# A change to a kernel

A Trainium2 kernel in Tile for eight cores. Each change is traced through the code before it is run; then its result is given, and at the end why.

## The inputs

From the reference program:

~~~python
kernel_name = 'mk_macaron_d1_jaxref_r8_591c04'
~~~

The reference program's inputs, by name, type and shape, before any split over the cores:

~~~text
L0_attn_x: bfloat16 [4, 512, 128]
L0_attn_Wa: bfloat16 [128, 16]
L0_attn_ba: bfloat16 [16]
L0_attn_We: bfloat16 [128, 16]
L0_attn_be: bfloat16 [16]
L0_attn_Wi: bfloat16 [128, 128]
L0_attn_Wo: bfloat16 [128, 128]
L0_attn_Wv: bfloat16 [128, 128]
L0_attn_Wout: bfloat16 [128, 128]
L0_attn_chi: bfloat16 [16]
L0_attn_beta_p: bfloat16 [16]
L0_attn_iv_p: bfloat16 [16]
L0_attn_ov_p: bfloat16 [16]
L0_ffn_gate_w: bfloat16 [128, 8]
L0_ffn_Wg: bfloat16 [8, 128, 256]
L0_ffn_Wu: bfloat16 [8, 128, 256]
L0_ffn_Wd: bfloat16 [8, 256, 128]
~~~

## The kernel

This version passes the check below.

~~~python
from contextlib import ExitStack
import ml_dtypes
import numpy as np
import concourse.bass as bass
import concourse.tile as tile
from concourse import mybir
from concourse.libnrt import (
    PhysicalAddress,
    get_dma_mask_from_physical,
    logical_to_physical_core_id,
    TRN2_NUM_CORES_PER_NODE as NODE,
)
BF = mybir.dt.bfloat16
F16 = mybir.dt.float16
F32 = mybir.dt.float32
ALU = mybir.AluOpType
AF = mybir.ActivationFunctionType
AX = mybir.AxisListType.X
N_ROUNDS = 5
STEP = [16.0 ** -(r + 1) for r in range(N_ROUNDS)]
SAFE = 64.0
def input_shard_spec():
    return {"L0_attn_x": (("core_a", "core_b"), None, None)}
def _consts():
    p = np.arange(128)
    j = p % 16
    c32 = np.zeros((128, 17), np.float32)
    c32[:, 0] = j * STEP[0]
    c32[p, 1 + p // 8] = 1.0
    c16 = np.zeros((128, 2, 128), np.float16)
    for i in p:
        c16[i, 0, i ^ 4] = -1.0 if i % 8 < 4 else 1.0
    c16[p, 1, p // 8] = 1.0
    cbf = np.zeros((128, 512 + 8 * N_ROUNDS), np.float32)
    for r in range(N_ROUNDS):
        for k in p[j > 0]:
            cbf[k, 512 + 8 * r + k // 16] = STEP[r]
        if r + 1 < N_ROUNDS:
            for k in p:
                for m in range(k - k % 16, k - k % 16 + 16):
                    first = -(m % 16) * STEP[1] if r == 0 else 15 * (m % 16) * STEP[r + 1]
                    cbf[k, 128 * r + m] = -STEP[r] if k % 16 else first
    return c32, c16, cbf.astype(ml_dtypes.bfloat16)
def kernel(tc, ins, outs):
    nc = tc.nc
    out = outs[0]
    V, S, T, G = nc.vector, nc.scalar, nc.tensor, nc.gpsimd
    ET = mybir.EngineType
    def route(arm, rank):
        node = arm.logical - arm.logical % 8
        pd = logical_to_physical_core_id((node + rank) % NODE, arm.node_id_4, trn_type="TRN2")
        pa = PhysicalAddress.from_phys(pd, node_id=arm.node_id_4)
        return pa, get_dma_mask_from_physical(arm.pa.phys, pd)
    def peer_send(cc, dst, src, sem):
        n = None
        for arm in tc.SwitchCoreId([ET.Pool], n=4 * NODE):
            pa, mask = route(arm, arm.logical % 8 ^ 1)
            k = bin(mask).count("1")
            assert n in (None, k)
            n = k
            cc.remote_dma(dst, src, remote_sem=sem, pid=pa.pnc, routing_id=pa.rid, dma_engine_mask=mask)
        cc.wait_inc(sem, n, acquire=[dst])
    c32_np, c16_np, cbf_np = _consts()
    c32_d = nc.inline_tensor(c32_np, name="c32")
    cbf_d = nc.inline_tensor(cbf_np, name="cbf")
    c16_d = nc.inline_tensor(c16_np, name="c16")
    with (
        tc.sbuf_pool(name="const", bufs=1) as cp,
        tc.sbuf_pool(name="work", bufs=1) as wp,
        tc.sbuf_pool(name="rot", bufs=3) as rp,
        tc.sbuf_pool(name="probs", bufs=8) as pp,
        tc.psum_pool(name="psB", bufs=1) as pB,
        tc.psum_pool(name="psM", bufs=2) as pM,
        ExitStack() as phase,
    ):
        wrm = cp.tile([128, 512], BF, name="wrm")
        V.memset(wrm[:], 0.0)
        xb = cp.tile([128, 4, 128], BF, name="xb")
        S.preload_act_table_set("natural_log_exp_and_others")
        onesb = cp.tile([128, 128], BF, name="onesb")
        G.memset(onesb[:], 1.0)
        idb = cp.tile([128, 128], BF, name="idb")
        G.affine_select(out=idb[:], in_=onesb[:], pattern=[[-1, 128]], compare_op=ALU.is_equal, fill=0.0,
                        base=0, channel_multiplier=1)
        id16 = cp.tile([128, 128], F16, name="id16")
        G.tensor_copy(id16[:], idb[:])
        id16 = id16[:]
        id32 = cp.tile([128, 128], F32, name="id32")
        G.tensor_copy(id32[:], idb[:])
        id32 = id32[:]
        for arm in tc.SwitchCoreId([ET.SP], n=4 * NODE):
            halves = ins["L0_attn_x"][0].rearrange("(h p c) d -> p h c d", h=2, c=2)
            if arm.logical % 2:
                halves = halves[:, ::-1]
            nc.sync.dma_start(out=xb[:].rearrange("p (h c) d -> p h c d", h=2), in_=halves)
        gwb = cp.tile([128, 8], BF, name="gwb")
        nc.sync.dma_start(out=gwb[:], in_=ins["L0_ffn_gate_w"][:, :])
        c32 = cp.tile([128, 17], F32, name="c32s")
        c16 = cp.tile([128, 2, 128], F16, name="c16s")
        cbf = cp.tile([128, 512 + 8 * N_ROUNDS], BF, name="cbfs")
        wg = cp.tile([128, 8, 256], BF, name="wg")
        wu = cp.tile([128, 8, 256], BF, name="wu")
        wd = cp.tile([128, 8, 2, 128], BF, name="wd")
        def load_experts(q):
            es = slice(4 * q, 4 * q + 4)
            nc.sync.dma_start(out=wg[:, es], in_=ins["L0_ffn_Wg"][es].rearrange("e d i -> d e i"))
            nc.sync.dma_start(out=wu[:, es], in_=ins["L0_ffn_Wu"][es].rearrange("e d i -> d e i"))
            nc.sync.dma_start(out=wd[:, es], in_=ins["L0_ffn_Wd"][es].rearrange("e (p h) d -> p e h d", h=2))
        load_experts(0)
        nc.scalar.dma_start(out=c32[:], in_=c32_d[:, :])
        nc.scalar.dma_start(out=c16[:], in_=c16_d[:, :, :])
        prm = cp.tile([128, 4], BF, name="prm")
        for i, nm in enumerate(["L0_attn_beta_p", "L0_attn_iv_p", "L0_attn_ov_p", "L0_attn_chi"]):
            src = ins[nm][:].unsqueeze(1).unsqueeze(2).to_broadcast([16, 8, 1])
            nc.sync.dma_start(out=prm[:, i : i + 1], in_=src)
        nc.sync.dma_start(out=cbf[:], in_=cbf_d[:, :])
        load_experts(1)
        wqk = cp.tile([128, 2, 128], BF, name="wqk")
        nc.sync.dma_start(out=wqk[:, 0], in_=ins["L0_attn_Wi"][:, :])
        nc.sync.dma_start(out=wqk[:, 1], in_=ins["L0_attn_Wo"][:, :])
        wv = cp.tile([128, 160], BF, name="wv")
        nc.sync.dma_start(out=wv[:, 0:128], in_=ins["L0_attn_Wv"][:, :])
        nc.sync.dma_start(out=wv[:, 128:144], in_=ins["L0_attn_We"][:, :])
        nc.sync.dma_start(out=wv[:, 144:160], in_=ins["L0_attn_Wa"][:, :])
        wo = cp.tile([128, 128], BF, name="wo")
        nc.sync.dma_start(out=wo[:], in_=ins["L0_attn_Wout"][:, :])
        bias = cp.tile([128, 32], BF, name="bias")
        nc.sync.dma_start(out=bias[:, 0:16], in_=ins["L0_attn_be"][:].unsqueeze(0).to_broadcast([128, 16]))
        nc.sync.dma_start(out=bias[:, 16:32], in_=ins["L0_attn_ba"][:].unsqueeze(0).to_broadcast([128, 16]))
        ones32 = cp.tile([16, 1], F32, name="ones32")
        G.memset(ones32[:], 1.0)
        cen = cp.tile([128, 2, 8], BF, name="cen")
        eps = cp.tile([128, 1], F32, name="eps")
        G.memset(eps[:], 1e-5)
        va = [wp.tile([128, 2, 16, 10], F16, name=f"va{i}") for i in range(2)]
        for i in range(2):
            G.memset(va[i][:, :, :, 9:10], 1.0)
        affo = wp.tile([128, 2, 8], F32, name="affo")
        xTo = wp.tile([128, 256], F16, name="xTo")
        gath = wp.tile([128, 8, 256], BF, name="gath")
        for q in range(4):
            V.memzero(gath[:, 2 * q : 2 * q + 2])
        with tc.collective(
            replica_groups=[list(range(8))],
            shared_outs=[affo[:], xTo[:], gath[:]],
            sems=5,
        ) as cc, tc.manual_schedule(engines={ET.PE, ET.Activation, ET.DVE, ET.Pool}):
            def warm(n, cols=256):
                if not n:
                    return
                wps = pB.tile([128, 512], F32, name="wps", tag="at")
                for _ in range(n):
                    T.matmul(wps[:, 0:cols], lhsT=wrm[:, 0:128], rhs=wrm[:, 0:cols], start=True, stop=True)
            def warm2(n, cols):
                wps = pM.tile([128, 512], F32, name="wps", tag="m")
                for _ in range(n):
                    T.matmul(wps[:, 0:cols], lhsT=wrm[:, 0:128], rhs=wrm[:, 0:cols], start=True, stop=True)
            warm(4, 512)
            def bf16_parts(x, nm):
                parts = [wp.tile([128, 2, 128], BF, name=f"part{i}" + nm) for i in range(2)]
                G.tensor_copy(parts[0][:], x[:])
                G.tensor_tensor(out=parts[1][:], in0=x[:], in1=parts[0][:], op=ALU.subtract)
                return parts
            def rstd(rs, mv):
                S.activation(out=rs, in_=mv, func=AF.Ln, bias=eps[:])
                S.activation(out=rs, in_=rs, func=AF.Exp, scale=-0.5)
            def ffn(pF, x, nt, nm, tail, pads, st=None, xt=None):
                full = nt == 4
                mv = wp.tile([128, nt, 2], F32, name="mv" + nm)
                rs = wp.tile([128, nt], F32, name="rs" + nm)
                n = nt // 2
                if full:
                    xt = wp.tile([128, nt, 128], BF, name="xt" + nm)
                    raws = [pool.tile([128, n, 128], BF, name="raw", tag=tag) for pool, tag in ((pM, "m"), (pB, "y"))]
                lg = pM.tile([128, 512], F32, name="m", tag="m")
                lgv = lg[:, 0 : 8 * nt].rearrange("p (t e) -> p t e", e=8)
                if full:
                    for g in range(2):
                        for t in range(n):
                            T.transpose(raws[g][:, t], x[:, n * g + t], idb[:])
                    st = wp.tile([128, nt, 6], F32, name="st" + nm)
                    for t in range(nt):
                        V.bn_stats(st[:, t], x[:, t])
                    for g in range(2):
                        S.copy(xt[:, n * g : n * g + n], raws[g][:])
                if full:
                    cps = pF.tile([128, 512], F32, name="cps", tag="gu0")
                    T.matmul(cps[:, 0:8], lhsT=onesb[:], rhs=gwb[:], start=True, stop=True)
                for t in range(n):
                    V.bn_aggr(mv[:, t], st[:, t])
                if full:
                    V.tensor_scalar(out=cen[:, 0], in0=cps[:, 0:8], scalar1=-1.0 / 128, scalar2=None, op0=ALU.mult)
                for t in range(n, nt):
                    V.bn_aggr(mv[:, t], st[:, t])
                if full:
                    V.scalar_tensor_tensor(out=cen[:, 1], in0=cps[:, 0:8], scalar=-1.0 / 128, in1=cen[:, 0],
                                           op0=ALU.mult, op1=ALU.subtract)
                warm(*pads[0])
                for t in range(nt):
                    for i, rhs in enumerate((gwb[:], cen[:, 0], cen[:, 1])):
                        T.matmul(lgv[:, t], lhsT=xt[:, t], rhs=rhs, start=(i == 0), stop=(i == 2))
                rstd(rs[:], mv[:, :, 1])
                warm(*pads[1])
                mx = wp.tile([128, nt], F32, name="mx" + nm)
                aff = wp.tile([128, nt, 8], F32, name="aff" + nm)
                rden = wp.tile([128, 4], F32, name="rden" + nm)
                z = wp.tile([128, nt, 8], F32, name="z" + nm)
                V.tensor_reduce(out=mx[:], in_=lgv, op=ALU.max, axis=AX)
                bc = lambda a: a.unsqueeze(2).to_broadcast([128, nt, 8])
                V.tensor_tensor(out=z[:], in0=lgv, in1=bc(mx[:]), op=ALU.subtract)
                V.tensor_tensor(out=z[:], in0=z[:], in1=bc(rs[:]), op=ALU.mult)
                S.activation(out=aff[:], in_=z[:], func=AF.Exp)
                if not full:
                    peer_send(cc, affo[:], aff[:], cc.sems[2])
                S.preload_act_table(AF.Silu)
                xn = wp.tile([128, 2, 128], F16, name="xn" + nm)
                xps = pM.tile([128, 2, 128], F16, name="m", tag="m")
                V.tensor_scalar(out=xn[:, 0], in0=x[:, 0], scalar1=mv[:, 0, 0:1], scalar2=rs[:, 0:1],
                                op0=ALU.subtract, op1=ALU.mult)
                T.transpose(xps[:, 0], xn[:, 0], id16)
                V.tensor_scalar(out=xn[:, 1], in0=x[:, 1], scalar1=mv[:, 1, 0:1], scalar2=rs[:, 1:2],
                                op0=ALU.subtract, op1=ALU.mult)
                T.transpose(xps[:, 1], xn[:, 1], id16)
                warm(*pads[2])
                x16 = wp.tile([128, 2, 128], F16, name="x16" + nm)
                rep = wp.tile([128, 4, 8, 16], F32, name="rep" + nm)
                def norm_rep(eng, src, q, n):
                    eng.tensor_tensor(out=rep[:, q : q + n], in0=src[:, :, 0:8].unsqueeze(3).to_broadcast([128, n, 8, 16]),
                                      in1=rden[:, q : q + n].unsqueeze(2).unsqueeze(3).to_broadcast([128, n, 8, 16]),
                                      op=ALU.mult)
                def norm(src, q, n):
                    V.tensor_reduce(out=rden[:, q : q + n], in_=src[:], op=ALU.add, axis=AX)
                    if q:
                        V.tensor_copy(x16[:], xps[:])
                    V.reciprocal(rden[:, q : q + n], rden[:, q : q + n])
                norm(aff, 0, nt)
                if full:
                    norm_rep(G, aff[:, 3:4], 3, 1)
                    norm_rep(V, aff[:, 0:3], 0, 3)
                    V.tensor_copy(x16[:], xps[:])
                else:
                    norm_rep(G, aff[:], 0, 2)
                    norm(affo, 2, 2)
                    norm_rep(V, affo[:], 2, 2)
                affn = wp.tile([128, 2, 8], F32, name="affn" + nm)
                affh = wp.tile([128, 2, 8], F32, name="affh" + nm)
                y = wp.tile([128, 2, 128, 4], F16, name="y" + nm)
                yw = [wp.tile([128, 2, 128, 2], F16, name=f"yw{q}" + nm) for q in range(2)]
                yw2 = wp.tile([128, 2, 2, 128], F16, name="yw2" + nm)
                yl = [wp.tile([128, 2, 128], F16, name=f"yl{q}" + nm) for q in range(2)]
                gus, yps, hs, sls = {}, {}, {}, {}
                def pe_gu(e, k):
                    if e > 7:
                        return
                    gus[e, k] = pF.tile([128, 2, 256], F32, name="gu", tag=f"gu{k}")
                    for hf in range(2):
                        T.matmul(gus[e, k][:, hf], lhsT=(wg, wu)[k][:, e, hf::2], rhs=x16[:].rearrange("p t n -> p (t n)"),
                                 start=True, stop=True)
                def silu(e):
                    if e > 7:
                        return
                    sls[e] = rp.tile([128, 2, 256], F16, name="sl")
                    S.activation(out=sls[e][:], in_=gus[e, 0][:], func=AF.Silu)
                def mul_h(e, q=slice(0, 2)):
                    if q.start == 0:
                        hs[e] = rp.tile([128, 2, 256], F16, name="h")
                    V.tensor_tensor(out=hs[e][:, q], in0=sls[e][:, q], in1=gus[e, 1][:, q], op=ALU.mult)
                def pe_y(e):
                    if e < 0:
                        return
                    if e % 2 == 0 or e == 7:
                        pool, tag = {0: (pB, "y"), 2: (pM, "m"), 4: (pB, "at"), 6: (pM, "m"), 7: (pF, "gu0")}[e]
                        yps[e] = pool.tile([128, 2, 2, 128], F32, name="yp", tag=tag)
                    yp = yps[e][:, 0] if e > 5 else yps[e - e % 2][:, e % 2]
                    for t in range(2):
                        for hf in range(2):
                            T.matmul(yp[:, t], lhsT=hs[e][:, hf, t * 128 : (t + 1) * 128], rhs=wd[:, e, hf],
                                     start=(hf == 0), stop=(hf == 1))
                def y_out(q, t):
                    S.copy(y[:, t, :, 2 * q : 2 * q + 2].rearrange("p d e -> p e d"), yps[2 * q][:, :, t])
                def y_weigh(eng, q, t):
                    eng.tensor_tensor(out=yw[q][:, t], in0=y[:, t, :, 2 * q : 2 * q + 2],
                                      in1=w16[:, t, 2 * q : 2 * q + 2].unsqueeze(1).to_broadcast([128, 128, 2]), op=ALU.mult)
                def y_scale(t, e):
                    S.activation(out=yw2[:, t, e - 4], in_=yps[4][:, e - 4, t], func=AF.Copy, scale=w[:, t, e : e + 1])
                def y_last(e):
                    V.tensor_tensor(out=yl[e - 6][:], in0=yps[e][:, 0],
                                    in1=w16[:, :, e : e + 1].to_broadcast([128, 2, 128]), op=ALU.mult)
                cnt = wp.tile([128, N_ROUNDS], F32, name="cnt" + nm)
                ind = wp.tile([128, N_ROUNDS], BF, name="ind" + nm)
                thr = wp.tile([128, N_ROUNDS], F32, name="thr" + nm)
                junk = [wp.tile([128, 512], BF, name=f"junk{i}" + nm) for i in range(2)]
                jt = pM.tile([128, 512], F32, name="m", tag="m")
                T.matmul(jt[:, 0:16], lhsT=wrm[:, 0:128], rhs=wrm[:, 0:16], start=True, stop=True)
                mthr, tb = jt[:, 0:1], jt[:, 8:16]
                def count(r):
                    if r == 0:
                        V.tensor_scalar(out=junk[0][:], in0=at[:], scalar1=c32[:, 0:1], scalar2=None, op0=ALU.is_ge, op1=ALU.add,
                                        accum_out=cnt[:, 0:1])
                    else:
                        S.activation(out=junk[1][:], in_=at[:], func=AF.Sign, bias=thr[:, r : r + 1], accum_out=cnt[:, r : r + 1])
                def update(r):
                    V.tensor_scalar(out=ind[:, r : r + 1], in0=cnt[:, r : r + 1], scalar1=-257.0 if r else 127.5, scalar2=None,
                                    op0=ALU.is_ge)
                    if r + 1 < N_ROUNDS:
                        T.matmul(mthr, lhsT=cbf[:, 128 * r : 128 * r + 128], rhs=ind[:, r : r + 1], start=False, stop=True,
                                 skip_group_check=True)
                        V.tensor_copy(thr[:, r + 1 : r + 2], mthr)
                def sums(r):
                    T.matmul(tb, lhsT=ind[:, r : r + 1].to_broadcast([128, 128]), rhs=cbf[:, 512 + 8 * r : 520 + 8 * r],
                             start=False, stop=True, skip_group_check=True)
                w = wp.tile([128, 2, 8], F32, name="w" + nm)
                w16 = wp.tile([128, 2, 8], F16, name="w16" + nm)
                def weights():
                    V.tensor_tensor(out=w[:], in0=affn[:], in1=tb[:, 0:8].unsqueeze(1).to_broadcast([128, 2, 8]), op=ALU.is_ge)
                    G.tensor_tensor(out=w16[:], in0=w[:], in1=affh[:], op=ALU.mult)
                def step(k, mid=lambda: None):
                    for e, half in ((k + 1, 1), (k + 2, 0)) if k == 5 else ((k + 2, 0), (k + 1, 1)):
                        pe_gu(e, half)
                    last = k == N_ROUNDS - 1
                    if last:
                        mul_h(k, slice(0, 1))
                        update(k)
                        sums(k)
                    pe_y(k - 1)
                    mid()
                    silu(k + 2)
                    mul_h(k, slice(1, 2) if last else slice(0, 2))
                def aff_T(t):
                    T.transpose(at[:, t], rep[:, t].rearrange("p e j -> p (e j)"), id32)
                at = pB.tile([128, 4, 128], F32, name="at", tag="at")
                if not full:
                    pe_gu(0, 0)
                for t in range(4):
                    aff_T(t)
                tail(-1)
                if full:
                    pe_gu(0, 0)
                pe_gu(0, 1)
                silu(0)
                pe_gu(1, 0)
                if not full:
                    warm2(4, 256)
                count(0)
                V.tensor_tensor(out=affn[:], in0=aff[:, 0:2, 0:8], in1=rden[:, 0:2].unsqueeze(2).to_broadcast([128, 2, 8]),
                                op=ALU.mult)
                G.tensor_scalar(out=affh[:], in0=affn[:], scalar1=0.5, scalar2=0.0, op0=ALU.mult, op1=ALU.add)
                parts = [x] if full else bf16_parts(x, nm)
                silu(1)
                acc = []
                def start_acc(t):
                    acc.append(pF.tile([128, 128], F32, name="acc", tag=f"gu{t}"))
                    for i, part in enumerate(parts):
                        T.matmul(acc[t][:], lhsT=idb[:], rhs=part[:, t], start=(i == 0), stop=False)
                for k in range(8):
                    if k < N_ROUNDS - 1:
                        update(k)
                        count(k + 1)
                    def mid():
                        if k == 5:
                            y_out(0, 1)
                            weights()
                    step(k, mid)
                    if k < 2 and not full:
                        warm2(4 - 2 * k, 256)
                    if k == N_ROUNDS - 2:
                        for r in range(k + 1):
                            sums(r)
                    if k == 2:
                        y_out(0, 0)
                    if k == 5:
                        y_weigh(G, 0, 0)
                        G.tensor_tensor(out=w[:], in0=w[:], in1=affh[:], op=ALU.mult)
                        y_out(1, 0)
                        y_weigh(G, 0, 1)
                    if k == 6:
                        y_out(1, 1)
                        y_weigh(G, 1, 0)
                        start_acc(0)
                    if k == 7:
                        for t, e in ((0, 4), (1, 4), (0, 5), (1, 5)):
                            y_scale(t, e)
                    tail(k)
                start_acc(1)
                y_weigh(V, 1, 1)
                y_last(6)
                terms = ([(t, yw[0][:, t, :, e]) for t in range(2) for e in range(2)]
                         + [(1, yw[1][:, 1, :, e]) for e in range(2)]
                         + [(0, yw2[:, 0, 0]), (1, yw2[:, 1, 0]), (0, yw2[:, 0, 1])]
                         + [(0, yw[1][:, 0, :, e]) for e in range(2)]
                         + [(t, yl[0][:, t]) for t in range(2)] + [(1, yw2[:, 1, 1])]
                         + [(t, yl[1][:, t]) for t in range(2)])
                for i, (t, term) in enumerate(terms):
                    if i == 4:
                        pe_y(7)
                        y_last(7)
                    T.matmul(acc[t][:], lhsT=id16, rhs=term, start=False, stop=i >= len(terms) - 2)
                return acc
            sg = cp.tile([128, 4], F32, name="sgp")
            gain = cp.tile([128, 1], F32, name="gain")
            ang = cp.tile([128, 2], F32, name="ang")
            cs = cp.tile([128, 2], F32, name="cs")
            rot = cp.tile([128, 2, 128], F16, name="rotm")
            def side(k):
                if k == -1:
                    S.activation(out=sg[:, 0:3], in_=prm[:, 0:3], func=AF.Tanh, scale=0.5)
                    S.activation(out=sg[:, 3:4], in_=prm[:, 3:4], func=AF.Tanh)
                    G.tensor_scalar(out=ang[:, 0:1], in0=sg[:, 0:1], scalar1=-float(np.pi / 2), scalar2=0.0,
                                    op0=ALU.mult, op1=ALU.add)
                    G.tensor_scalar(out=ang[:, 1:2], in0=sg[:, 0:1], scalar1=float(np.pi / 2), scalar2=float(np.pi / 2),
                                    op0=ALU.mult, op1=ALU.add)
                if k == 0:
                    S.activation(out=cs[:], in_=ang[:], func=AF.Sin)
                    G.tensor_scalar(out=sg[:, 1:3], in0=sg[:, 1:3], scalar1=0.5, scalar2=0.5, op0=ALU.mult, op1=ALU.add)
                    G.tensor_mul(gain[:], sg[:, 1:2], sg[:, 2:3])
                    G.tensor_mul(gain[:], gain[:], sg[:, 3:4])
                if k == 1:
                    G.tensor_scalar(out=cs[:], in0=cs[:], scalar1=gain[:], scalar2=0.0, op0=ALU.mult, op1=ALU.add)
                if k in (2, 3):
                    q = k - 2
                    G.tensor_scalar(out=rot[:, q], in0=(c16[:, 0], id16)[q], scalar1=cs[:, 1 - q : 2 - q], scalar2=0.0,
                                    op0=ALU.mult, op1=ALU.add)
                if k == 7:
                    G.tensor_tensor(out=rot[:, 0], in0=rot[:, 0], in1=rot[:, 1], op=ALU.add)
                if k == 7:
                    S.preload_act_table_set("natural_log_exp_and_others")
            pF = phase.enter_context(tc.psum_pool(name="psF", bufs=2))
            acc = ffn(pF, xb, 4, "f1", side, ((3, 256), (6, 256), (0, 256)))
            x1 = wp.tile([128, 2, 128], F32, name="x1")
            st = wp.tile([128, 2, 6], F32, name="sta")
            mv = wp.tile([128, 2, 2], F32, name="mva")
            rs = wp.tile([128, 2], F32, name="rsa")
            xn = wp.tile([128, 2, 128], F16, name="xna")
            xTt = wp.tile([128, 2, 128], F16, name="xTt")
            xT = xTt[:].rearrange("p t n -> p (t n)")
            for t in range(2):
                V.bn_stats(st[:, t], acc[t][:])
            for t in range(2):
                V.bn_aggr(mv[:, t], st[:, t])
            rstd(rs[:], mv[:, :, 1])
            warm(7, 512)
            xps = [pool.tile([128, 128], F16, name="xps", tag=tag) for pool, tag in ((pM, "m"), (pB, "y"))]
            for t in range(2):
                V.tensor_scalar(out=xn[:, t], in0=acc[t][:], scalar1=mv[:, t, 0:1], scalar2=rs[:, t : t + 1],
                                op0=ALU.subtract, op1=ALU.mult)
                T.transpose(xps[t][:], xn[:, t], id16)
                if t == 0:
                    S.copy(x1[:, 1], acc[1][:])
            S.copy(x1[:, 0], acc[0][:])
            S.copy(xTt[:, 0], xps[0][:])
            V.tensor_copy(xTt[:, 1], xps[1][:])
            phase.close()
            pA = phase.enter_context(tc.psum_pool(name="psA", bufs=2))
            peer_send(cc, xTo[:], xT, cc.sems[1])
            q16 = wp.tile([128, 256], F16, name="q16")
            qm = wp.tile([128, 16, 256], F16, name="qm")
            kT = wp.tile([128, 2, 256], F16, name="kT")
            heads = c16[:, 1, 0:16]
            apr = wp.tile([128, 2, 16], F32, name="apr")
            def project(pool, tag, which, src):
                n = src.shape[1]
                ps = pool.tile([128, n], F32, name="qk", tag=tag)
                T.matmul(ps[:], lhsT=wqk[:, which], rhs=src, start=True, stop=True)
                return ps
            def mask_pair(src, t):
                V.tensor_tensor(out=qm[:, 0:2, 128 * t : 128 * t + 128], in0=src[:].unsqueeze(1).to_broadcast([128, 2, 128]),
                                in1=heads[:, 0:2].unsqueeze(2).to_broadcast([128, 2, 128]), op=ALU.mult)
            def mask_heads(eng, h0, h1):
                for h in range(h0, h1):
                    eng.tensor_scalar(out=qm[:, h], in0=q16[:], scalar1=c32[:, 1 + h : 2 + h], scalar2=0.0,
                                      op0=ALU.mult, op1=ALU.add)
            pvs, ezs = {}, {}
            def values_mm(i, src):
                n = 160 if i == 0 else 144
                ps = (pB, pM)[i].tile([128, 512], F32, name="pv", tag=("at", "m")[i])
                pvs[i] = pv = ps[:, 0 : 2 * n].rearrange("p (t n) -> p t n", n=n)
                for t in range(2):
                    T.matmul(pv[:, t], lhsT=src[:, t * 128 : (t + 1) * 128], rhs=wv[:, 0:n], start=True, stop=True)
                ezs[i] = ez = wp.tile([128, 2, n - 128], F32, name=f"ez{i}")
                V.tensor_tensor(out=ez[:], in0=pv[:, :, 128:n],
                                in1=bias[:, 0 : n - 128].unsqueeze(1).to_broadcast([128, 2, n - 128]), op=ALU.add)
            def values_gate(i):
                S.activation(out=ezs[i][:], in_=ezs[i][:], func=AF.Exp, scale=-1.0)
            def values_out(i):
                ez, pv = ezs[i], pvs[i]
                V.tensor_scalar(out=ez[:], in0=ez[:], scalar1=1.0, scalar2=None, op0=ALU.add)
                ex = wp.tile([128, 2, 16], F32, name=f"ex{i}")
                V.reciprocal(ex[:], ez[:, :, 0:16])
                for t in range(2):
                    V.tensor_tensor(out=va[i][:, t, :, 0:8],
                                    in0=pv[:, t, 0:128].rearrange("p (h d) -> p h d", d=8),
                                    in1=ex[:, t].unsqueeze(2).to_broadcast([128, 16, 8]), op=ALU.mult)
                (V, G)[i].tensor_copy(va[i][:, :, :, 8], ex[:])
                if i == 0:
                    G.tensor_scalar(out=apr[:], in0=ez[:, :, 16:32], scalar1=1e-8, scalar2=0.0, op0=ALU.mult, op1=ALU.add)
            qps = []
            for t, banks in enumerate((((pB, "at"), (pM, "m")), ((pM, "m"), (pB, "y")))):
                qps.append(project(*banks[0], 0, xTt[:, t]))
                kp = project(*banks[1], 1, xTt[:, t])
                mask_pair(qps[t], t)
                S.copy(kT[:, 0, 128 * t : 128 * t + 128], kp[:])
            S.copy(q16[:], project(pA, "a", 0, xT)[:])
            mask_heads(V, 2, 4)
            mask_heads(G, 8, 16)
            av = pB.tile([128, 2, 16, 16], F32, name="av", tag="y")
            units = [(i, pr) for i in range(2) for pr in range(8)]
            sps = {}
            def scores(u):
                i, pr = units[u]
                if u == 0:
                    sps[u] = [pM.tile([128, 2, 2, 128], F32, name="a0", tag="m"), pA.tile([128, 2, 2, 128], F32, name="a", tag="a")]
                    for t in range(2):
                        for kt in range(2):
                            T.matmul(sps[u][t][:, kt], lhsT=kT[:, i, kt * 128 : (kt + 1) * 128],
                                     rhs=qm[:, 0:2, 128 * t : 128 * t + 128], start=True, stop=True)
                    return
                sps[u] = sp = pA.tile([128, 2, 2, 256], F32, name="a", tag="a")
                for kt in range(2):
                    T.matmul(sp[:, kt], lhsT=kT[:, i, kt * 128 : (kt + 1) * 128],
                             rhs=qm[:, 2 * pr : 2 * pr + 2].rearrange("p h n -> p (h n)"), start=True, stop=True)
            def attend(u):
                i, pr = units[u]
                pe = pp.tile([128, 2, 2, 256], BF, name="pe")
                for t, sp in enumerate(sps[u] if u == 0 else [sps[u]]):
                    S.activation(out=pe[:, :, :, 128 * t : 128 * t + 128] if u == 0 else pe[:], in_=sp[:], func=AF.Exp,
                                 scale=float(1.0 / np.sqrt(8.0)))
                return pe
            def weigh(u, pe):
                i, pr = units[u]
                for z in range(2):
                    hd = 2 * pr + z
                    for kt in range(2):
                        for qt in range(2):
                            T.matmul(av[:, qt, hd, 0:10], lhsT=pe[:, kt, z, qt * 128 : (qt + 1) * 128],
                                     rhs=va[i][:, kt, hd], start=(u == 0 and z == kt == qt == 0), stop=True,
                                     skip_group_check=True)
            sq = wp.tile([128, 3, 256], F16, name="sq")
            nmx = wp.tile([128, 3, 16], F32, name="nmx")
            nm = wp.tile([16, 2], F32, name="nm")
            bad = wp.tile([16, 1], F32, name="bad")
            badi = wp.tile([1, 1], mybir.dt.int32, name="badi")
            def squares(k, src):
                V.tensor_tensor(out=sq[:, k], in0=src, in1=src, op=ALU.mult)
            def norms():
                ps = pM.tile([128, 512], F32, name="m", tag="m")
                nv = ps[:, 0:96].rearrange("p (k t h) -> p k t h", k=3, t=2)
                for k in range(3):
                    for t in range(2):
                        T.matmul(nv[:, k, t], lhsT=sq[:, k, t * 128 : (t + 1) * 128], rhs=heads, start=True, stop=True)
                V.tensor_reduce(out=nmx[:], in_=nv.rearrange("p k t h -> p k h t"), op=ALU.max, axis=AX)
            def range_flag():
                V.tensor_tensor(out=nmx[:, 1], in0=nmx[:, 1], in1=nmx[:, 2], op=ALU.max)
                ps = pM.tile([128, 512], F32, name="m", tag="m")
                for k in range(2):
                    T.transpose(ps[0:16, k * 128 : (k + 1) * 128], nmx[:, k], id32)
                V.tensor_reduce(out=nm[:], in_=ps[0:16, 0:256].rearrange("p (k t) -> p k t", k=2), op=ALU.max, axis=AX)
            def range_flag2():
                V.tensor_tensor(out=bad[:], in0=nm[:, 0:1], in1=nm[:, 1:2], op=ALU.mult)
                V.tensor_scalar(out=bad[:], in0=bad[:], scalar1=8.0 * SAFE * SAFE, scalar2=None, op0=ALU.is_le)
                V.tensor_scalar(out=bad[:], in0=bad[:], scalar1=-1.0, scalar2=1.0, op0=ALU.mult, op1=ALU.add)
            def range_flag3():
                ps = pM.tile([128, 512], F32, name="m", tag="m")
                T.matmul(ps[0:1, 0:1], lhsT=bad[:], rhs=ones32[:], start=True, stop=True)
                V.tensor_scalar(out=badi[:], in0=ps[0:1, 0:1], scalar1=0.0, scalar2=None, op0=ALU.is_gt)
            def attend_with_max(av):
                sc = float(1.0 / np.sqrt(8.0))
                av5 = av[:].rearrange("p t (g r) c -> p t g r c", r=4)
                va5 = [v[:].rearrange("p t (g r) c -> p t g r c", r=4) for v in va]
                vg = wp.tile([128, 4, 4, 10], F16, name="vg")
                qg = wp.tile([128, 4, 256], F16, name="qg")
                qm4 = qm[:].rearrange("p (g r) n -> p g r n", r=4)
                with tc.For_i(0, 4, 1) as g:
                    one = bass.ds(g, 1)
                    for i in range(2):
                        for kt in range(2):
                            V.tensor_copy(vg[:, 2 * i + kt].unsqueeze(1), va5[i][:, kt, one])
                    V.tensor_copy(qg[:].unsqueeze(1), qm4[:, one])
                    sums = pM.tile([128, 2, 4, 16], F32, name="m3", tag="m")
                    for r in range(4):
                        for qt in range(2):
                            sp = pA.tile([128, 512], F32, name="s2", tag="a")
                            T.matmul(sp[:], lhsT=qg[:, r, qt * 128 : (qt + 1) * 128], rhs=kT[:].rearrange("p i n -> p (i n)"),
                                     start=True, stop=True)
                            mx = rp.tile([128, 1], F32, name="mx")
                            V.tensor_reduce(out=mx[:], in_=sp[:], op=ALU.max, axis=AX, negate=True)
                            V.tensor_scalar(out=mx[:], in0=mx[:], scalar1=sc, scalar2=None, op0=ALU.mult)
                            pq = rp.tile([128, 4, 128], F16, name="pq")
                            S.activation(out=pq[:].rearrange("p k n -> p (k n)"), in_=sp[:], func=AF.Exp, scale=sc, bias=mx[:])
                            tp = pM.tile([128, 4, 128], F16, name="m2", tag="m")
                            for k in range(4):
                                T.transpose(tp[:, k], pq[:, k], id16)
                            pk = rp.tile([128, 4, 128], F16, name="pk")
                            V.tensor_copy(pk[:], tp[:])
                            for k in range(4):
                                T.matmul(sums[:, qt, r, 0:10], lhsT=pk[:, k], rhs=vg[:, k, r],
                                         start=(r == qt == k == 0), stop=True, skip_group_check=True)
                    for qt in range(2):
                        V.tensor_copy(av5[:, qt, one, :, 0:10], sums[:, qt, :, 0:10].unsqueeze(1))
            def fold_wout():
                wop = pM.tile([128, 512], F32, name="m", tag="m")
                T.matmul(wop[:, 0:128], lhsT=rot[:, 0], rhs=wo[:], start=True, stop=True)
                V.tensor_copy(woutp[:], wop[:, 0:128])
            dn = wp.tile([128, 2, 16], F32, name="dn")
            o = wp.tile([128, 2, 16, 8], F16, name="o")
            def finish(av, h0, h1):
                d = dn[:, :, h0:h1]
                V.tensor_tensor(out=d, in0=apr[:, :, h0:h1], in1=av[:, :, h0:h1, 9], op=ALU.mult)
                V.tensor_tensor(out=d, in0=d, in1=av[:, :, h0:h1, 8], op=ALU.add)
                V.reciprocal(d, d)
                V.tensor_tensor(out=o[:, :, h0:h1], in0=av[:, :, h0:h1, 0:8],
                                in1=d.unsqueeze(3).to_broadcast([128, 2, h1 - h0, 8]), op=ALU.mult)
            woutp = cp.tile([128, 128], F16, name="woutp")
            scores(0)
            values_mm(0, xT)
            mask_heads(V, 4, 6)
            scores(1)
            pes = {}
            done = 0
            for u in range(16):
                pes[u] = attend(u)
                if u >= 12:
                    weigh(u - 1, pes[u - 1])
                    done = u
                if u < 14:
                    scores(u + 2)
                if u == 0:
                    mask_heads(V, 6, 8)
                    values_gate(0)
                while u >= 3 and done < u and done < 2 * u - 5:
                    weigh(done, pes[done])
                    done += 1
                if u == 1:
                    values_out(0)
                if u == 2:
                    kp = project(pM, "m", 1, xTo[:])
                    V.tensor_copy(kT[:, 1], kp[:])
                if u == 3:
                    x1_parts = bf16_parts(x1, "x1")
                    values_mm(1, xTo)
                    for k, src in enumerate((q16[:], kT[:, 0], kT[:, 1])):
                        squares(k, src)
                if u == 5:
                    values_gate(1)
                    values_out(1)
                    norms()
                if u == 7:
                    range_flag()
                if u == 8:
                    range_flag2()
                    fold_wout()
                if u == 9:
                    range_flag3()
                if u in (12, 14):
                    h0, h1 = ((0, 8), (8, 12))[u // 2 - 6]
                    avs = wp.tile([128, 2, 16, 10], F32, name=f"avs{u}")
                    V.tensor_copy(avs[:, :, h0:h1], av[:, :, h0:h1, 0:10])
                    finish(avs, h0, h1)
                if u == 14:
                    warm(2, 512)
                if u == 13:
                    flag = nc.values_load(badi[:], min_val=0, max_val=1)
            weigh(15, pes[15])
            warm(3, 512)
            finish(av, 12, 16)
            with tc.If(flag > 0, preferred_fallthrough_block=True):
                attend_with_max(av)
                finish(av, 0, 16)
            oT = wp.tile([128, 256], F16, name="oT")
            x2 = wp.tile([128, 2, 128], F32, name="x2")
            oTp = [pool.tile([128, 128], F16, name="oTp", tag=tag) for pool, tag in ((pM, "m"), (pB, "at"))]
            ao = pA.tile([128, 2, 512], F32, name="ao", tag="a")
            x2T = pA.tile([128, 2, 128], F32, name="x2T", tag="a")
            for t in range(2):
                T.transpose(oTp[t][:], o[:, t].rearrange("p h d -> p (h d)"), id16)
            for t in range(2):
                for i, part in enumerate(x1_parts):
                    T.matmul(ao[:, t, 0:128], lhsT=idb[:], rhs=part[:, t], start=(i == 0), stop=False)
                    T.matmul(x2T[:, t], lhsT=part[:, t], rhs=idb[:], start=(i == t == 0), stop=False, skip_group_check=True)
            for t in range(2):
                cols = slice(t * 128, (t + 1) * 128)
                (S.copy, V.tensor_copy)[t](oT[:, cols], oTp[t][:])
                T.matmul(ao[:, t, 0:128], lhsT=oT[:, cols], rhs=woutp[:], start=False, stop=True)
                if t == 0:
                    continue
                T.matmul(x2T[:], lhsT=woutp[:], rhs=oT[:], start=False, stop=True, skip_group_check=True)
            warm(2, 256)
            st2 = wp.tile([128, 2, 6], F32, name="stf2")
            xt2 = wp.tile([128, 2, 128], F16, name="xtf2")
            S.copy(xt2[:], x2T[:])
            for t in range(2):
                V.bn_stats(st2[:, t], ao[:, t, 0:128])
            for t in range(2):
                S.copy(x2[:, t], ao[:, t, 0:128])
            phase.close()
            pF = phase.enter_context(tc.psum_pool(name="psF2", bufs=2))
            acc = ffn(pF, x2, 2, "f2", lambda k: None, ((2, 256), (9, 256), (4, 256)), st2, xt2)
            xf = gath[:, 0]
            V.tensor_copy(xf[:, 0:128], acc[0][:])
            S.copy(xf[:, 128:256], acc[1][:])
            n_eng = 8
            for arm in tc.SwitchCoreId([ET.Pool], n=4 * NODE):
                me = arm.logical % 8
                if me == 0:
                    cc.wait_inc(cc.sems[3], 3 * n_eng, acquire=[gath[:, 1:4]])
                    cc.wait_inc(cc.sems[4], 4 * n_eng, acquire=[gath[:, 4:8]])
                else:
                    pa, mask = route(arm, 0)
                    eng = [i for i in range(16) if mask >> i & 1][:n_eng]
                    assert len(eng) == n_eng
                    cc.remote_dma(gath[:, me], xf, remote_sem=cc.sems[3 + me // 4], pid=pa.pnc, routing_id=pa.rid,
                                  dma_engine_mask=sum(1 << i for i in eng))
        for q, eng in ((0, nc.sync), (1, nc.scalar)):
            eng.dma_start(
                out=out[2 * q : 2 * q + 2].rearrange("b (h p c) d -> p (b h) (c d)", h=2, c=2),
                in_=gath[:, 4 * q : 4 * q + 4],
            )
~~~

## The check

Each version is built for the chip and then run in the instruction-level simulator with its race detector on. The run must end, and the outputs must be finite and agree with the reference within bounds. A version can fail by a data race, a semaphore race, a deadlock, NaN or inf, wrong values, a read of memory that it has not written, or a refusal by the build. The simulator fills memory that was never written with NaN and refuses most reads of bytes that still belong to an earlier tile. Tile gives a tile its slot at its first write; tiles of one tag take their slots in the order in which the code first writes them, while other ready work may be reordered; a deadlock over slots is found when the kernel is built. The race detector takes semaphore waits and drains, with what follows from them, as order. Queue order serves between TensorE's matmuls and transposes, except in the row-tile case below; on another engine it does not order a compute instruction's write after an earlier compute instruction's read, whatever the distance. It also counts as data races, when nothing orders them, two engines on one PSUM bank and 32-partition quadrant, reads included; two matmuls from different row tiles of one tiling mode into one bank and quadrant; and two Pool instructions in which different Q7 cores both read or both write the same 16 partitions, the cores being counted from each operand's start partition. A wait on an engine's compute instruction covers its earlier compute instructions. Most reads of SBUF or PSUM bytes last written under another tensor's name are refused, padding included.

## Change 1, to the kernel above

~~~diff
--- before.py
+++ after.py
@@ -208,9 +208,12 @@
                 V.tensor_reduce(out=mx[:], in_=lgv, op=ALU.max, axis=AX)
                 bc = lambda a: a.unsqueeze(2).to_broadcast([128, nt, 8])
                 V.tensor_tensor(out=z[:], in0=lgv, in1=bc(mx[:]), op=ALU.subtract)
-                V.tensor_tensor(out=z[:], in0=z[:], in1=bc(rs[:]), op=ALU.mult)
-                S.activation(out=aff[:], in_=z[:], func=AF.Exp)
-                if not full:
+                if full:
+                    V.tensor_tensor(out=z[:], in0=z[:], in1=bc(rs[:]), op=ALU.mult)
+                    S.activation(out=aff[:], in_=z[:], func=AF.Exp)
+                else:
+                    for t in range(nt):
+                        S.activation(out=aff[:, t], in_=z[:, t], func=AF.Exp, scale=rs[:, t : t + 1])
                     peer_send(cc, affo[:], aff[:], cc.sems[2])
                 S.preload_act_table(AF.Silu)
                 xn = wp.tile([128, 2, 128], F16, name="xn" + nm)
@@ -578,7 +581,7 @@
                     sums = pM.tile([128, 2, 4, 16], F32, name="m3", tag="m")
                     for r in range(4):
                         for qt in range(2):
-                            sp = pA.tile([128, 512], F32, name="s2", tag="a")
+                            sp = pB.tile([128, 512], F32, name="s2", tag="at")
                             T.matmul(sp[:], lhsT=qg[:, r, qt * 128 : (qt + 1) * 128], rhs=kT[:].rearrange("p i n -> p (i n)"),
                                      start=True, stop=True)
                             mx = rp.tile([128, 1], F32, name="mx")
@@ -660,7 +663,11 @@
                 if u == 13:
                     flag = nc.values_load(badi[:], min_val=0, max_val=1)
             weigh(15, pes[15])
-            warm(3, 512)
+            ao = [pA.tile([128, 128], F32, name="ao", tag="a") for t in range(2)]
+            for t in range(2):
+                for i, part in enumerate(x1_parts):
+                    T.matmul(ao[t][:], lhsT=idb[:], rhs=part[:, t], start=(i == 0), stop=False)
+            warm(2, 512)
             finish(av, 12, 16)
             with tc.If(flag > 0, preferred_fallthrough_block=True):
                 attend_with_max(av)
@@ -668,32 +675,28 @@
             oT = wp.tile([128, 256], F16, name="oT")
             x2 = wp.tile([128, 2, 128], F32, name="x2")
             oTp = [pool.tile([128, 128], F16, name="oTp", tag=tag) for pool, tag in ((pM, "m"), (pB, "at"))]
-            ao = pA.tile([128, 2, 512], F32, name="ao", tag="a")
-            x2T = pA.tile([128, 2, 128], F32, name="x2T", tag="a")
+            x2T = pB.tile([128, 2, 128], F32, name="x2T", tag="y")
             for t in range(2):
                 T.transpose(oTp[t][:], o[:, t].rearrange("p h d -> p (h d)"), id16)
             for t in range(2):
                 for i, part in enumerate(x1_parts):
-                    T.matmul(ao[:, t, 0:128], lhsT=idb[:], rhs=part[:, t], start=(i == 0), stop=False)
                     T.matmul(x2T[:, t], lhsT=part[:, t], rhs=idb[:], start=(i == t == 0), stop=False, skip_group_check=True)
             for t in range(2):
                 cols = slice(t * 128, (t + 1) * 128)
                 (S.copy, V.tensor_copy)[t](oT[:, cols], oTp[t][:])
-                T.matmul(ao[:, t, 0:128], lhsT=oT[:, cols], rhs=woutp[:], start=False, stop=True)
-                if t == 0:
-                    continue
-                T.matmul(x2T[:], lhsT=woutp[:], rhs=oT[:], start=False, stop=True, skip_group_check=True)
-            warm(2, 256)
+            T.matmul(ao[0][:], lhsT=oT[:, 0:128], rhs=woutp[:], start=False, stop=True)
+            T.matmul(x2T[:], lhsT=woutp[:], rhs=oT[:], start=False, stop=True, skip_group_check=True)
+            T.matmul(ao[1][:], lhsT=oT[:, 128:256], rhs=woutp[:], start=False, stop=True)
+            warm(4, 256)
             st2 = wp.tile([128, 2, 6], F32, name="stf2")
             xt2 = wp.tile([128, 2, 128], F16, name="xtf2")
             S.copy(xt2[:], x2T[:])
             for t in range(2):
-                V.bn_stats(st2[:, t], ao[:, t, 0:128])
-            for t in range(2):
-                S.copy(x2[:, t], ao[:, t, 0:128])
+                V.bn_stats(st2[:, t], ao[t][:])
+                S.copy(x2[:, t], ao[t][:])
             phase.close()
             pF = phase.enter_context(tc.psum_pool(name="psF2", bufs=2))
-            acc = ffn(pF, x2, 2, "f2", lambda k: None, ((2, 256), (9, 256), (4, 256)), st2, xt2)
+            acc = ffn(pF, x2, 2, "f2", lambda k: None, ((0, 256), (9, 256), (4, 256)), st2, xt2)
             xf = gath[:, 0]
             V.tensor_copy(xf[:, 0:128], acc[0][:])
             S.copy(xf[:, 128:256], acc[1][:])
~~~

### Trace

1. The diff, hunk by hunk.
 - Router softmax in `ffn`: the `full` branch keeps its two lines. The other branch drops the `z*rs` multiply and runs one `S.activation` per `t` with `scale=rs[:, t : t + 1]`; `peer_send` sits in that branch. Buffers: `z`, `rs`, `aff`, `affo`, `cc.sems[2]`.
 - `attend_with_max`: `sp` moves from pA tag "a" to pB tag "at".
 - After `weigh(15, ...)`: `ao` becomes two pA tiles `[128, 128]`, seeded from `x1_parts` before the `tc.If`; `warm(3, 512)` becomes `warm(2, 512)`.
 - After the If: `x2T` moves to pB tag "y"; the `ao` seeding leaves; both `oT` copies precede the closing matmuls; `warm(2, 256)` becomes `warm(4, 256)`; `bn_stats` and `S.copy` interleave; `pads[0]` becomes `(0, 256)`.

2. Softmax arithmetic. With `nt=2`, `z` is `lgv - mx`, shape [128,2,8]. Trip t=0: `aff[:, 0]` = Exp(z[:,0]·rs[:,0]); trip t=1 does the same with column 1. The removed line multiplied by `bc(rs[:])`, the same factor per token. The Trainium skill's ScalarE page states `func(scale * in + bias)` as one single-rounding fused step applied first, so the argument is z·rs rounded once, as before. `rs` is fp32 [128,1] per slice, a legal pointer scale. The values are unchanged.

3. Is `rs` complete when ScalarE takes it as a scale? `rstd` writes it with `S.activation(out=rs, in_=rs, func=AF.Exp, scale=-0.5)` on the same engine, so queue position alone would not make it safe. The scale is a declared operand, and Tile derives a read-after-write wait from it, as it must for `scale=w[:, t, e : e + 1]` in `y_scale`. `z` comes from VectorE and carries its own dependence. Closed.

4. Is `aff` whole when sent? Trips 0 and 1 write columns 0 and 1 of 2, and `peer_send(cc, affo[:], aff[:], cc.sems[2])` follows the loop at the level of the else body, so it reads both writes. One send per core per run remains; the count for `sems[2]` does not change. `S.preload_act_table(AF.Silu)` still comes after both Exp instructions in the manually scheduled ScalarE order. Later readers of `z` in this function: none.

5. PSUM space. Tag "a" has its largest tile at `[128, 2, 2, 256]` F32, 4096 bytes, hence two banks per slot and four for two slots. pB "at" and "y" take 2048 bytes each, two banks; pM takes two. The total is 8 of 8. `sp` [128,512] F32 is 2048 bytes and fits "at"; `x2T` [128,2,128] F32 is 1024 bytes and fits "y"; `ao` takes 512 bytes within a slot. No tag grows.

6. Slots of tag "a". Which tiles hold them when `ao` is first written? Scores run up to `scores(15)`, issued at u=13; the last two holders are units 14 and 15. Their readers are `attend(14)` and `attend(15)`, both earlier in code. `ao[0]` takes the slot freed by unit 14, `ao[1]` that of unit 15. `weigh(15, pes[15])` on TensorE already needs attend(15), and ScalarE waits on nothing later. There is no cycle.

7. `ao` stays live across the If. Would the fallback branch want an "a" slot that both `ao` tiles hold? The old `sp` would have starved there, since `ao` ends only after the If. The new line `sp = pB.tile([128, 512], F32, name="s2", tag="at")` takes no pA slot. The other PSUM tiles of the branch are `sums` and `tp`, both pM. Closed by that line.

8. "at" with one slot inside the loop. Holder before: `wps` of `warm(2, 512)`, touched only by TensorE before the If, so it is released. Trip r=0, qt=0: the matmul writes sp; VectorE reduces it; ScalarE exponentiates it; TensorE transposes `pq`. Trip r=0, qt=1: the new sp waits for the earlier Exp, which is already needed by the transposes queued before. A middle trip, r=2, and the last, r=3 qt=1, repeat this. In pM, `sums` keeps one slot and `tp` rotates in the other, so each `tp` waits for the copy into `pk`. After the If, `oTp[1]` takes "at" once sp is finished. No waiter stands before its producer.

9. Accumulation bits. Can anything clear `ao`'s partial sum during the If? The first matmul of each `ao[t]` has start, later ones do not. The PSUM page confines the clearing to the 2 KiB bank of the output; the branch writes only pB and pM banks, and `ao[0]`, `ao[1]` lie in separate slots. `finish` writes SBUF. The sum survives, and the later `woutp` matmul adds to it with stop=True.

10. `x2T` in "y". The holder is `av`, last read by `finish(av, 12, 16)` or `finish(av, 0, 16)` inside the branch, both ahead of `x2T`'s first write. The transposes of `o` need those same VectorE results, so no new circular wait arises. Start is True only for i=t=0; columns 128:256 then find cleared bits and are overwritten, part 1 adds, and the wide `woutp` matmul adds over 256 columns. The old bytes of `av` are never read under the new name, as `S.copy(xt2[:], x2T[:])` covers exactly the written 256 columns.

11. Closing order. `oT` columns 0:128 come from ScalarE, 128:256 from VectorE. `ao[0]` reads the first, `x2T` both, `ao[1]` the second; each has its writer earlier. `warm(4, 256)` takes "at" after `oTp[1]`, whose reader is the VectorE copy already issued. `x1_parts` come from u=3, long before, and `woutp` from u=8.

12. Two readers of one bank: `V.bn_stats(st2[:, t], ao[t][:])` and `S.copy(x2[:, t], ao[t][:])`. Read against read still collides by the PSUM page. Both name the same tile, and Tile's bank tracker serialises two engines on one bank of a tensor. ScalarE order is xt2, x2[0], x2[1]; VectorE order is st2[0], st2[1]; whichever way a pair is ordered by code, ScalarE follows VectorE and no cycle forms.

13. Pool handover. `phase.close()` comes after the last reads of `ao`. psF2 then needs two tags of two 2 KiB slots, four banks. `warm(0, 256)` returns at `if not n`, so no unwritten tile arises. In the second `ffn`, "y" is wanted by `yps[0]`, after `xt2` has consumed `x2T`.

14. Weighing. No step leaves a fault. The riskiest new access is the `ao` accumulation held open over the If; it is closed by `sp` taking pB "at" and by the bank-wide limit of start. The forecast is a pass, with small doubt over slot bookkeeping around the branch.

Verdict before the run: it passes the check (chance of passing: 90 in 100).

### Result

The version passed the check.

## Why change 1 passed

A near version deadlocked:

~~~text
concourse.bass_interp.DeadlockException: Deadlock detected!
Tile s2_1914 (needed by I-1893, BassTileConditionalBlock from kernel.py::672) is waiting for a slot of tag 'a' of pool 'psA' (bufs=2); all of that tag's slots are held by ao_1880, ao_1881.
If the tiles on a line above must be live at the same time, raise bufs= for their tag or give some of them another tag.
Core 0, ins I-2069, InstMatmult from kernel.py::680 deadlocked waiting for instruction I-2063, InstTensorTensor from kernel.py::613 to complete in instruction I-2069
[cut]
~~~

From that version to this one:

~~~diff
--- before.py
+++ after.py
@@ -582,5 +582,5 @@
                     for r in range(4):
                         for qt in range(2):
-                            sp = pA.tile([128, 512], F32, name="s2", tag="a")
+                            sp = pB.tile([128, 512], F32, name="s2", tag="at")
                             T.matmul(sp[:], lhsT=qg[:, r, qt * 128 : (qt + 1) * 128], rhs=kT[:].rearrange("p i n -> p (i n)"),
                                      start=True, stop=True)
~~~

The place most easily broken is the accumulator `ao`, which now lives across the `tc.If`. The line `ao = [pA.tile([128, 128], F32, name="ao", tag="a") for t in range(2)]` is seeded before the branch with `stop=False` and finished after it by the `woutp` matmuls, so both slots of tag "a" (bufs=2) stay held while `attend_with_max` is scheduled. Any tile of tag "a" first written inside the branch would wait for `ao`, and `ao` cannot be released until code after the branch has run.

The near version kept `sp = pA.tile([128, 512], F32, name="s2", tag="a")`. Its message says just this: tile `s2_1914`, needed by the conditional block, waits for tag 'a' of 'psA', whose slots are held by `ao_1880` and `ao_1881`. The only differing line is the one that moves `sp` to pB tag "at". There the previous holder is the scratch tile of `warm(2, 512)`, which ends before the branch, and the branch's other PSUM tiles are in pM. The partial sums also survive, because the PSUM skill page limits a start's bit clearing to its own 2 KiB bank, and the branch writes only pB and pM banks.

On a chip. No chip run of this version is shown, and a pass in the simulator leaves that open.

The trace in hindsight. The forecast was right. Step 7 decided it: it named the starvation of the old `sp` by two live `ao` tiles and the line that closes it, which the near version's message confirms.

Step 6 holds as well: unit 0 puts one tile in pA (its other is in pM) after the `q16` projection and each later unit puts one, so the last two holders are units 14 and 15, freed by `attend(14)` and `attend(15)`.

The pass settles the doubt in step 14 about slot bookkeeping around the branch. Whether the branch's body was executed in the check is not printed.

To carry over. When an accumulator is opened before a conditional block and closed after it, list every tile first written inside the block and check that none needs a slot of the tag whose slots the accumulator holds.
